# A change to a kernel

A Trainium2 kernel in raw Bass. Each change is traced through the code before it is run; then its result is given, and at the end why.

## The kernel

This version passes the check below. Parts that the changes do not touch are left out, as marked.

~~~python
from contextlib import ExitStack
import concourse.bass as bass
from concourse import mybir
P = 128
F32 = mybir.dt.float32
ALU = mybir.AluOpType
ACT = mybir.ActivationFunctionType
AX = mybir.AxisListType
EPS = 1e-5
def mamba_layer(nc, x, in_proj_w, conv_w, conv_b, x_proj_w, dt_proj_w, dt_proj_b, A_log, D, out_proj_w,
                ln_g, ln_b, W1, W2, w1_turned, w2_turned, bc_scratch, x_all, x_mid):
    B, L, DM = x.shape
    DIN, N = A_log.shape
    R = x_proj_w.shape[1] - 2 * N
    TAPS = conv_w.shape[1]
    T = B * L
    BLOCKS = T // P
    C = 512
    CHUNKS = T // C
    SEQ_CHUNKS = L // C
    CB = C // P
    HALVES = DIN // P
    S, DG = 4, 32
    Q = P // DG
    G = HALVES * Q
    J = N // S
    K = G * J
    DA_RING, H_RING = 8, 16
    UZ = 3
    PAD = TAPS - 1
    EARLY = 2 * CB
    assert DM == P and N == S * J and K % H_RING == 0 and 2 * N + R <= P
    with ExitStack() as ctx:
        def sb(name, shape):
            return ctx.enter_context(nc.sbuf_tensor(name, shape, F32))
        def bank(name):
            return ctx.enter_context(nc.psum_tensor(name, [P, C], F32))
        def sem(name):
            return ctx.enter_context(nc.semaphore(name))
        win = sb("win", [P, 2 * DIN])
        w_tap = sb("w_tap", [P, TAPS, DIN])
        conv_b_half = sb("conv_b_half", [P, HALVES])
        w_xproj = sb("w_xproj", [P, HALVES, P])
        w_dt = sb("w_dt", [P, DIN])
        dt_bias = sb("dt_bias", [P, HALVES])
        a_log = sb("a_log", [P, HALVES, N])
        a_neg = sb("a_neg", [P, HALVES, N])
        a_rep = sb("a_rep", [P, G, J])
        d_skip = sb("d_skip", [P, HALVES])
        w_out = sb("w_out", [P, HALVES, DM])
# ... lines 51 to 56 stand in the diff
        stats = sb("stats", [P, BLOCKS, 6])
        mv = sb("mv", [P, BLOCKS, 2])
        var_eps = sb("var_eps", [P, BLOCKS])
        neg_half = sb("neg_half", [P, BLOCKS])
        rstd = sb("rstd", [P, BLOCKS])
        var2 = sb("var2", [P, BLOCKS])
# ... lines 63 to 68 stand in the diff
        ln = sb("ln", [P, HALVES, C])
        relu = sb("relu", [P, HALVES, C])
        e = sb("e", [P, HALVES, C])
        u = sb("u", [P, UZ, HALVES, C])
        zg = sb("zg", [P, UZ, HALVES, C])
        w = sb("w", [P, 2, HALVES, C])
        delta = sb("delta", [P, HALVES, C])
        conv_rep = delta[:, :, :].rearrange("p h t -> p (h t)").rearrange("p (d k) -> p d k", k=TAPS)
        delta_rep = sb("delta_rep", [P, G, C])
        bc = sb("bc", [P, C])
        bc_rep = sb("bc_rep", [P, 2, 2 * J, C])
        da = sb("da", [P, DA_RING, C])
        h = sb("h", [P, H_RING, C])
        carry = sb("carry", [P, CHUNKS + B, K])
        yg = sb("yg", [P, HALVES, C])
        base = sb("base", [P, CB, P])
        w_ps = [bank("w_ps0"), bank("w_ps1")]
        dbu = [bank("dbu0"), bank("dbu1")]
        y_ps = [bank("y_ps0"), bank("y_ps1")]
        pa = [bank("pa0"), bank("pa1")]
        x_in = [sem(f"x_in{i}") for i in range(BLOCKS // 8)]
        weights_in = sem("weights_in")
# ... lines 91 to 98 stand in the diff
        zeroed = sem("zeroed")
        wtap_ready = sem("wtap_ready")
        aneg_ready = sem("aneg_ready")
        arep_mm = sem("arep_mm")
        arep_ready = sem("arep_ready")
        stats_done = sem("stats_done")
        aggr_done = sem("aggr_done")
# ... lines 106 to 109 left out
        norm_ready = sem("norm_ready")
        halfbias_ready = sem("halfbias_ready")
        xh_ready = sem("xh_ready")
        tr_done = sem("tr_done")
# ... lines 114 to 117 left out
        zmm_done = sem("zmm_done")
# ... lines 119 to 125 left out
        dact_done = sem("dact_done")
# ... lines 127 to 131 left out
        delta_ready = sem("delta_ready")
        w_ready = sem("w_ready")
        drep_landed = [sem(f"drep_landed{gr}") for gr in range(G)]
        wrep_ready = sem("wrep_ready")
        exp_done = sem("exp_done")
        mul_done = sem("mul_done")
        scan_done = sem("scan_done")
# ... lines 139 to 145 stand in the diff
        x1_done = sem("x1_done")
        mid_out = sem("mid_out")
        ts_done = sem("ts_done")
        gather_step = sem("gather_step")
        consts_ready = sem("consts_ready")
# ... lines 151 to 159 stand in the diff
            return f + f // SEQ_CHUNKS
        def xn_cols(f, shift):
            return at(f * C + (f // SEQ_CHUNKS) * PAD + shift, C)
        def walk(eng, body):
            body(0, first=True, second=True, finish=False)
            with eng.Fori(1, CHUNKS - 2) as f:
                body(f, first=True, second=True, finish=True)
            body(CHUNKS - 2, first=False, second=True, finish=True)
            body(CHUNKS - 1, first=False, second=False, finish=True)
        block = ctx.enter_context(nc.Block())
        @block.sync
        def _(sp):
            x_v = x.rearrange("b (n p) d -> p (b n) d", p=P)
            for i in range(BLOCKS // 8):
                sp.dma_start(x_all[:, 8 * i:8 * i + 8, :], x_v[:, 8 * i:8 * i + 8, :]).then_inc(x_in[i], 16)
            sp.wait_ge(zeroed, 1)
# ... lines 176 to 185 stand in the diff
                    sp.wait_ge(bcrep_landed, 64 * n)
                sp.dma_start(bc_scratch, bc[0:2 * N, :]).then_inc(scr_written, 16)
                sp.wait_ge(scr_written, 16 * n + 16)
                if not isinstance(n, int) or n >= 2:
                    sp.wait_ge(consts_ready, 1)
                    sp.wait_ge(mul_done, K * n - K)
                    sp.wait_ge(hc_done, K * n - K)
                src = bc_scratch.rearrange("(j s) t -> s j t", s=S)
                for st in range(S):
                    dst = bc_rep[DG * st:DG * st + DG, at(n % 2, 1), :, :].rearrange("p o j t -> p (o j) t")
                    sp.dma_start(dst, src[st:st + 1, :, :].broadcast_to([DG, 2 * J, C])).then_inc(bcrep_landed, 16)
            def delta_replicate(n):
                sp.wait_ge(consts_ready, 1)
                sp.wait_ge(delta_ready, n + 1)
                for gr in range(G):
                    half, q = divmod(gr, Q)
                    if not isinstance(n, int) or n >= 1:
                        sp.wait_ge(exp_done, K * n - K + J * gr + J)
                    for st in range(S):
                        sp.dma_start(delta_rep[DG * st:DG * st + DG, gr, :],
# ... lines 206 to 218 stand in the diff
                sp.dma_start(x_mid.rearrange("b (n p) d -> p (b n) d", p=P), x_all[:, :, :]).then_inc(mid_out, 16)
                sp.wait_ge(mid_out, 16)
        @block.gpsimd
        def _(pool):
            g = nc.gpsimd
            g.memset(w_xproj[:, :, :], 0.0)
            g.memset(w_dt[:, :], 0.0).then_inc(zeroed, 1)
            g.memset(neg_half[:, :], -0.5)
            g.memset(ident[:, :], 0.0)
# ... lines 228 to 230 left out
            for b in range(B):
                last = g.memset(xn_t[:, b * (PAD + L):b * (PAD + L) + PAD], 0.0)
            last.then_inc(iota_done, 1)
            pool.wait_ge(iota_done, 1)
            g.affine_select(out=ident[:, :], in_=ident[:, :], compare_op=ALU.not_equal, fill=1.0, base=0,
# ... lines 236 to 240 left out
            for st in range(S):
                g.affine_select(out=gather[:, :], in_=gather[:, :], compare_op=ALU.not_equal, fill=1.0, base=-DG * st,
                                pattern=[[-1, DG]], channel_multiplier=1).then_inc(gather_step, 1)
                pool.wait_ge(gather_step, st + 1)
            g.memset(started[:, :], 0.0).then_inc(consts_ready, 1)
            def inverse_roots(part, lo, hi):
                pool.wait_ge(vareps_ready, part + 1)
                g.tensor_tensor(rstd[:, lo:hi], var_eps[:, lo:hi], neg_half[:, lo:hi], ALU.pow).then_inc(rstd_ready, 1)
                pool.wait_ge(var2_ready, part + 1)
                g.tensor_tensor(rstd2[:, lo:hi], var2[:, lo:hi], neg_half[:, lo:hi], ALU.pow).then_inc(rstd2_ready, 1)
            inverse_roots(0, 0, EARLY)
            pool.wait_ge(weights_in, 16 * WEIGHT_LOADS)
            for k in range(TAPS):
                last = g.tensor_tensor(w_tap[:, k, :], win[:, 0:DIN], conv_rep[:, :, k], ALU.mult)
            last.then_inc(wtap_ready, 1)
            inverse_roots(1, EARLY, BLOCKS)
            def softplus_sum(n):
# ... lines 258 to 260 left out
                g.tensor_tensor(flat, ln[:, :, :], flat, ALU.subtract).then_inc(d1_done, 1)
                pool.wait_ge(d1_done, n + 1)
                g.tensor_tensor(flat, flat, e[:, :, :], ALU.add).then_inc(d2_done, 1)
                pool.wait_ge(d2_done, n + 1)
                g.tensor_tensor(flat, flat, relu[:, :, :], ALU.add).then_inc(delta_ready, 1)
            softplus_sum(0)
            def body(f, first, second, finish):
                for gr in range(G):
                    if gr == 2 and second:
                        softplus_sum(f + 1)
                    pool.wait_ge(scan_done, K * f + J * gr + J)
                    at0 = (J * gr) % H_RING
                    g.tensor_copy(carry[:, at(slot(f) + 1, 1), J * gr:J * gr + J].rearrange("p o k -> p (o k)"),
                                  h[:, at0:at0 + J, C - 1]).then_inc(carry_saved, J)
                    pool.wait_ge(consts_ready, 1)
                    pool.wait_ge(carry_saved, K * f + J * gr + J)
                    if gr == 0:
                        pool.wait_ge(bcrep_landed, 64 * f + 64)
                    for j in range(J):
                        hk = h[:, at0 + j, :]
                        c_rep = bc_rep[:, at(f % 2, 1), J + j, :].rearrange("p o t -> p (o t)")
                        g.tensor_tensor(hk, hk, c_rep, ALU.mult).then_inc(hc_done, 1)
            walk(pool, body)
# ... lines 284 to 299 stand in the diff
                    last = v.bn_stats(stats[:, i, :], x_all[:, i, :])
                last.then_inc(stats_done, 1)
                dve.wait_ge(stats_done, part + 1)
                for i in range(lo, hi):
                    last = v.bn_aggr(mv[:, i, :], stats[:, i, :])
# ... lines 305 to 334 stand in the diff
                dve.wait_ge(uact_done, 2 * n + 2)
                v.scalar_tensor_tensor(out=chunk_copy(u, n), in0=chunk_copy(zg, n), scalar=1.0, in1=chunk_copy(u, n),
                                       op0=ALU.add, op1=ALU.mult).then_inc(u_ready, 1)
            def silu_z(n):
                for half in range(HALVES):
                    z = zg[:, at(n % UZ, 1), half, :].rearrange("p o t -> p (o t)")
                    dve.wait_ge(zact_done, 2 * n + half + 1)
                    v.scalar_tensor_tensor(out=z, in0=z, scalar=1.0, in1=pa[half][:, :],
                                           op0=ALU.add, op1=ALU.mult).then_inc(zg_done, 1)
            def log1p_grid(n):
                dve.wait_ge(e_ready, n + 1)
                if not isinstance(n, int) or n >= 1:
                    for gr in range(G):
                        dve.wait_ge(drep_landed[gr], 16 * S * n)
                    dve.wait_ge(w_ready, n)
                v.tensor_scalar(delta[:, :, :], e[:, :, :], 1.0, 1.0, ALU.add, ALU.subtract).then_inc(g_ready, 1)
            def delta_u(n):
                dve.wait_ge(delta_ready, n + 1)
                v.tensor_tensor(w[:, at(n % 2, 1), :, :].rearrange("p o h t -> p (o h) t"), delta[:, :, :],
                                u[:, at(n % UZ, 1), :, :].rearrange("p o h t -> p (o h) t"), ALU.mult).then_inc(w_ready, 1)
            def gate(f, half):
# ... lines 356 to 373 stand in the diff
                    dve.wait_ge(wrep_ready, G * f + gr + 1)
                if k == 0:
                    dve.wait_ge(bcrep_landed, 64 * f + 64)
                if not isinstance(f, int) or K * f + k >= 2:
                    dve.wait_ge(scan_done, K * f + k - 1)
                v.tensor_tensor(dbu[k % 2][:, :], w_ps[gr % 2][:, :],
                                bc_rep[:, at(f % 2, 1), j, :].rearrange("p o t -> p (o t)"),
                                ALU.mult).then_inc(mul_done, 1)
            def scan(f, k):
                gr, j = divmod(k, J)
                dve.wait_ge(exp_done, K * f + k + 1)
# ... lines 385 to 419 stand in the diff
                        gate(f, 0)
                    if first and k == 30:
                        silu_z(f + 2)
                    mul(f, k)
                    mul(f, k + 1)
                    scan(f, k)
# ... lines 426 to 432 stand in the diff
            act.dma_start(win[:, :], in_proj_w).then_inc(weights_in, 16)
            act.dma_start(delta[:, :, :].rearrange("p h t -> p (h t)"),
                          conv_w.rearrange("(o d) k -> o (d k)", o=1).broadcast_to([P, DIN * TAPS])).then_inc(weights_in, 16)
            for dst, src in ((conv_b_half, conv_b), (dt_bias, dt_proj_b), (d_skip, D)):
                for half in range(HALVES):
                    act.dma_start(dst[:, half:half + 1], src[P * half:P * half + P].rearrange("(p o) -> p o", o=1))\
                       .then_inc(weights_in, 16)
            act.dma_start(a_log[:, :, :], A_log.rearrange("(h p) n -> p h n", p=P)).then_inc(weights_in, 16)
            act.dma_start(w_out[:, :, :], out_proj_w.rearrange("(h p) n -> p h n", p=P)).then_inc(weights_in, 16)
            act.dma_start(g_col[:, :], ln_g.rearrange("(p o) -> p o", o=1)).then_inc(weights_in, 16)
# ... lines 443 to 449 stand in the diff
                             bias=b_col[:, :]).then_inc(xn_ready, 1)
            def tanh_u(n, half):
                pre = u[:, at(n % UZ, 1), half, :].rearrange("p o t -> p (o t)")
                th = zg[:, at(n % UZ, 1), half, :].rearrange("p o t -> p (o t)")
                act.wait_ge(consts_ready, 1)
                act.wait_ge(umm_done, 2 * n + half + 1)
                if not isinstance(n, int) or n >= UZ:
                    act.wait_ge(yg_done, 2 * (n - UZ) + half + 1)
                a.activation(pre, pa[1 - half][:, :], ACT.Identity, scale=0.5, bias=conv_b_half[:, half:half + 1])
                a.activation(th, pa[1 - half][:, :], ACT.Tanh, scale=0.5,
                             bias=conv_b_half[:, half:half + 1]).then_inc(uact_done, 1)
            def tanh_z(n, half):
                act.wait_ge(consts_ready, 1)
                act.wait_ge(zmm_done, 2 * n + half + 1)
                act.wait_ge(u_ready, n + 1)
                a.activation(zg[:, at(n % UZ, 1), half, :].rearrange("p o t -> p (o t)"), pa[half][:, :],
                             ACT.Tanh, scale=0.5).then_inc(zact_done, 1)
            def bc_out(n):
                act.wait_ge(xpmm_done, n + 1)
                if not isinstance(n, int) or n >= 1:
                    act.wait_ge(scr_written, 16 * n)
                    act.wait_ge(dmm_done, 2 * n)
                a.activation(bc[:, :], pa[1][:, :], ACT.Identity).then_inc(bc_ready, 1)
            def softplus_parts(n):
                for half in range(HALVES):
                    act.wait_ge(dmm_done, 2 * n + half + 1)
                    if half == 0 and (not isinstance(n, int) or n >= 1):
                        act.wait_ge(delta_ready, n)
                    a.activation(ln[:, half, :], pa[1 - half][:, :], ACT.Abs, bias=dt_bias[:, half:half + 1])
                    a.activation(relu[:, half, :], pa[1 - half][:, :], ACT.Relu,
                                 bias=dt_bias[:, half:half + 1]).then_inc(dact_done, 1)
                act.wait_ge(dact_done, 2 * n + 2)
                a.activation(e[:, :, :], ln[:, :, :], ACT.Exp, scale=-1.0).then_inc(e_ready, 1)
                act.wait_ge(e_ready, n + 1)
# ... lines 484 to 495 stand in the diff
                    act.wait_ge(drep_landed[gr], 16 * S * f + 16 * S)
                if not isinstance(f, int) or K * f + k >= DA_RING:
# ... lines 498 to 504 stand in the diff
            tanh_z(0, 1)
            bc_out(0)
            norm_out(1)
            softplus_parts(0)
            tanh_u(1, 0)
# ... lines 510 to 526 stand in the diff
                        norm_out(f + 2)
                    if second and k == 9:
                        softplus_parts(f + 1)
                    if finish and k == 13:
                        base_out(f - 1)
                    if first and k == 16:
# ... lines 533 to 543 stand in the diff
            def transpose_x(n):
                pe.wait_ge(xh_ready, n + 1)
                if not isinstance(n, int) or n >= 1:
                    pe.wait_ge(zg_done, 2 * n - 1)
                for b in range(CB):
                    last = t.transpose(pa[0][:, P * b:P * b + P], xh[:, b, :], ident[:, :])
                last.then_inc(tr_done, 1)
            def project_u(n, half):
                pe.wait_ge(xn_ready, n + 1)
                if not isinstance(n, int) or n >= 1:
                    pe.wait_ge(dact_done, 2 * n + half - 1)
                for k in range(TAPS):
                    last = t.matmul(pa[1 - half][:, :], w_tap[:, k, P * half:P * half + P], xn_t[:, xn_cols(n, k)],
                                    start=(k == 0), stop=(k == TAPS - 1))
                last.then_inc(umm_done, 1)
            def project_z(n):
                pe.wait_ge(uact_done, 2 * n + 2)
                for half in range(HALVES):
                    if half == 1 and (not isinstance(n, int) or n >= 3):
                        pe.wait_ge(x1_done, n - 2)
                    t.matmul(pa[half][:, :], win[:, DIN + P * half:DIN + P * half + P], xn_t[:, xn_cols(n, PAD)],
                             start=True, stop=True).then_inc(zmm_done, 1)
            def project_bc_dt(n):
                pe.wait_ge(u_ready, n + 1)
                pe.wait_ge(zg_done, 2 * n + 2)
                for half in range(HALVES):
                    last = t.matmul(pa[1][:, :], w_xproj[:, half, :],
                                    u[:, at(n % UZ, 1), half, :].rearrange("p o t -> p (o t)"),
                                    start=(half == 0), stop=(half == HALVES - 1))
                last.then_inc(xpmm_done, 1)
            def project_delta(n, first):
                pe.wait_ge(bc_ready, n + 1)
                for half in range(HALVES):
                    if half == 1 and first:
                        pe.wait_ge(xn_ready, n + 2)
                    t.matmul(pa[1 - half][:, :], w_dt[:, P * half:P * half + P], bc[:, :],
                             start=True, stop=True).then_inc(dmm_done, 1)
            def spread_w(f, gr):
                half, q = divmod(gr, Q)
                if gr == 0:
                    pe.wait_ge(w_ready, f + 1)
                if not isinstance(f, int) or f >= 1 or gr >= 2:
                    pe.wait_ge(mul_done, K * f + J * gr - J)
                t.matmul(w_ps[gr % 2][:, :], spread[:, q, :], w[:, at(f % 2, 1), half, :].rearrange("p o t -> p (o t)"),
                         start=True, stop=True).then_inc(wrep_ready, 1)
# ... lines 589 to 619 stand in the diff
            project_delta(0, first=True)
# ... lines 621 to 636 stand in the diff
                        spread_w(f, gr + 1)
                    elif second:
                        spread_w(f + 1, 0)
                    if second and gr == 0:
                        project_bc_dt(f + 1)
                        if first:
                            transpose_x(f + 2)
                        project_delta(f + 1, first)
                    if finish and gr == 1:
                        sum_states(f - 1, 3)
                    if first and gr == 2:
                        project_u(f + 2, 0)
                    if first and gr == 4:
                        project_u(f + 2, 1)
                    if finish and gr == 4:
                        if first:
                            pe.wait_ge(uact_done, 2 * f + 5)
                        elif second:
                            pe.wait_ge(dact_done, 2 * f + 3)
                        else:
                            pe.wait_ge(x1_done, f - 1)
                        project_out(f - 1)
                    if gr >= 3 and gr % 2:
# ... lines 660 to 665 stand in the diff
            project_out(CHUNKS - 1)
def expert_layer(nc, x_ext, centroids, gamma, beta, W1, b1, W2, b2, w1_turned, w2_turned, x_rows, out):
    F32, I32, BF16 = mybir.dt.float32, mybir.dt.int32, mybir.dt.bfloat16
    U32 = mybir.dt.uint32
    E, F, D = W1.shape
    BLOCKS = x_ext.shape[1]
    T = BLOCKS * P
    EXT = x_ext.shape[2]
    MEAN, SCALE_N, SCALE_B, SHIFT_B, ALPHA = range(D, D + 5)
    MAX_TILES = (T + E * (P - 1)) // P
    FC = F // P
    W1_AT, W2_AT, B2_AT = 0, F, 2 * F
    B1_AT = B2_AT + D
    GAMMA_AT, BETA_AT = B1_AT + FC, B1_AT + FC + 1
    REC = BETA_AT + 1
    CB = 512 // P
    CHUNKS = BLOCKS // CB
# ... lines 683 to 686 left out
    with ExitStack() as ctx:
        def sb(name, shape, dt=F32):
            return ctx.enter_context(nc.sbuf_tensor(name, shape, dt))
        def sem(name):
            return ctx.enter_context(nc.semaphore(name))
# ... lines 692 to 697 left out
        before = sb("before", [P, P])
# ... lines 699 to 723 left out
        first = sb("first", [P, BLOCKS])
# ... lines 725 to 820 left out
        def _(sp):
# ... lines 822 to 824 left out
            sp.dma_start(record[:, :, W1_AT:W1_AT + F], w1_turned).then_inc(weights_landed, 16)
            sp.dma_start(record[:, :, W2_AT:W2_AT + F], w2_turned).then_inc(weights_landed, 16)
# ... lines 827 to 848 left out
        def _(pool):
# ... lines 850 to 859 left out
            g.iota(io_c[:, :], [[1, BLOCKS]], base=-UNUSED // P, channel_multiplier=0).then_inc(setup_done, 1)
# ... lines 861 to 865 left out
            for part in range(2):
                some = slice(BLOCKS // 2 * part, BLOCKS // 2 * (part + 1))
                pool.wait_ge(fvar_done, part + 1)
                g.tensor_tensor(f_rstd[:, some], f_var[:, some], f_half[:, some], ALU.pow).then_inc(frstd_done, 1)
            for part in range(2):
                some = slice(BLOCKS // 2 * part, BLOCKS // 2 * (part + 1))
                pool.wait_ge(fvar2_done, part + 1)
# ... lines 873 to 895 left out
        def _(dve):
            v = nc.vector
            halves = [slice(BLOCKS // 2 * part, BLOCKS // 2 * (part + 1)) for part in range(2)]
            for part, some in enumerate(halves):
# ... lines 900 to 902 left out
                dve.wait_ge(fst_done, part + 1)
# ... lines 904 to 906 left out
                dve.wait_ge(fmv_done, part + 1)
                v.tensor_scalar(f_var[:, some], f_mv[:, some, 1], EPS, None, ALU.add).then_inc(fvar_done, 1)
                v.tensor_copy(x_ext[:, some, MEAN], f_mv[:, some, 0])
            for part, some in enumerate(halves):
                dve.wait_ge(frstd_done, part + 1)
# ... lines 912 to 916 left out
            for part, some in enumerate(halves):
                v.tensor_tensor(f_var2[:, some], f_mv[:, some, 1], f_rstd[:, some], ALU.mult).then_inc(fv1, 1)
                v.tensor_scalar(x_ext[:, some, SCALE_B], f_rstd[:, some], 1.0, None, ALU.add).then_inc(fscale_done, 1)
                v.scalar_tensor_tensor(out=x_ext[:, some, SHIFT_B], in0=f_mv[:, some, 0], scalar=-1.0, in1=f_rstd[:, some],
                                       op0=ALU.mult, op1=ALU.mult).then_inc(fscale_done, 1)
                dve.wait_ge(fv1, 2 * part + 1)
                v.tensor_tensor(f_var2[:, some], f_var2[:, some], f_rstd[:, some], ALU.mult).then_inc(fv1, 1)
                dve.wait_ge(fv1, 2 * part + 2)
                v.tensor_scalar(f_var2[:, some], f_var2[:, some], EPS, None, ALU.add).then_inc(fvar2_done, 1)
# ... lines 926 to 941 left out
            dve.wait_ge(score_done, CHUNKS)
# ... lines 943 to 954 left out
            for part, some in enumerate(halves):
                dve.wait_ge(frstd2_done, part + 1)
                v.tensor_tensor(x_ext[:, some, SCALE_N], f_rstd[:, some], f_rstd2[:, some], ALU.mult).then_inc(fsn_done, 1)
# ... lines 958 to 976 left out
            v.scalar_tensor_tensor(out=place_at[:, :], in0=tile_at[:, :], scalar=-float(P), in1=slot_f[:, :],
                                   op0=ALU.mult, op1=ALU.add).then_inc(place_step, 1)
# ... lines 979 to 982 left out
            v.tensor_scalar(carried[:, :, 0, :], is_tile[:, :, :], part_of[:, 0:1], None, ALU.mult).then_inc(parts_carried, 1)
# ... lines 984 to 1001 left out
            def normalise(i, u):
                dve.wait_ge(rows_in[u], 16 * (i // RING) + 16)
                if not isinstance(i, int) or i >= 2:
                    dve.wait_ge(xt_done, i - 1)
                v.tensor_scalar(xhat[:, u % 2, :], rows[:, u, 0:D], rows[:, u, MEAN:MEAN + 1], rows[:, u, SCALE_N:SCALE_N + 1],
                                ALU.subtract, ALU.mult).then_inc(xhat_ready, 1)
# ... lines 1008 to 1015 left out
            def finish(i, u):
                dve.wait_ge(mm2_done, i + 1)
                v.tensor_tensor(y2[:, u % 2, :], bk[6 + u % 2][:, 0:D], now[:, u, B2_AT:B2_AT + D],
                                ALU.add).then_inc(y2_ready, 1)
# ... lines 1020 to 1023 left out
                v.scalar_tensor_tensor(out=done_rows[:, u, :], in0=y2[:, u % 2, :], scalar=rows[:, u, ALPHA:ALPHA + 1],
                                       in1=base2[:, u % 2, :], op0=ALU.mult, op1=ALU.add).then_inc(done_ready, 1)
# ... lines 1026 to 1036 left out
        def _(act):
            a = nc.scalar
            for i, src in enumerate((centroids, gamma, beta)):
                act.dma_start(small_in[:, i, :], src).then_inc(small_landed, 16)
# ... lines 1041 to 1043 left out
            a.activation(record[:, :, BETA_AT], bk[7][:, 2 * E:3 * E], ACT.Identity).then_inc(smallt_ready, 1)
# ... lines 1045 to 1047 left out
            for c in range(CHUNKS):
# ... lines 1049 to 1051 left out
                a.activation(feats_t[:, c % 2, :], bk[4 + c % 2][:, :], ACT.Identity).then_inc(ftev_done, 1)
            act.wait_ge(route, 3)
            a.activation(neg_exp[:, :], best[:, :], ACT.Exp, scale=-1.0).then_inc(negexp_done, 1)
            def to_columns(i, u):
# ... lines 1056 to 1059 left out
                a.activation(xhat_t[:, u % 2, :], bk[u % 2][:, 0:P], ACT.Identity, scale=now[:, u, GAMMA_AT:GAMMA_AT + 1],
                             bias=now[:, u, BETA_AT:BETA_AT + 1]).then_inc(xtev_done, 1)
            def residual(i, u):
                act.wait_ge(rows_in[u], 16 * (i // RING) + 16)
                if not isinstance(i, int) or i >= 2:
                    act.wait_ge(done_ready, i - 1)
                a.activation(base2[:, u % 2, :], rows[:, u, 0:D], ACT.Identity,
                             scale=rows[:, u, SCALE_B:SCALE_B + 1], bias=rows[:, u, SHIFT_B:SHIFT_B + 1]).then_inc(base2_ready, 1)
            def relu(i, u):
# ... lines 1069 to 1071 left out
                for c in range(FC // 2):
                    last = a.activation(hidden_t[:, u % 2, P * c:P * c + P], bk[2 + u % 2][:, P * c:P * c + P], ACT.Relu,
                                        bias=now[:, u, B1_AT + c:B1_AT + c + 1])
# ... lines 1075 to 1083 left out
        def _(pe):
# ... lines 1085 to 1091 left out
            t.transpose(bk[3][:, 0:E * FC], b1_in[:, :], f_ident[0:E * FC, 0:E * FC]).then_inc(b1t_done, 1)
# ... lines 1093 to 1159 left out
def program(nc, mamba_inputs, ffn_inputs, out):
    x = mamba_inputs[0]
    T, DM = x.shape[0] * x.shape[1], x.shape[2]
    EXT = DM + 5
    bc_scratch = nc.dram_tensor("bc_scratch", (32, 512), F32, kind="Internal").ap()
    x_rows = nc.dram_tensor("x_rows", (T, EXT), F32, kind="Internal").ap()
    E, F, D = ffn_inputs[3].shape
    w1_turned = nc.dram_tensor("w1_turned", (D, E, F), F32, kind="Internal").ap()
    w2_turned = nc.dram_tensor("w2_turned", (D, E, F), F32, kind="Internal").ap()
# ... lines 1169 to 1174 left out
def kernel(**inputs):
# ... lines 1176 to 1180 left out
    def declare(name):
        a = _np.ascontiguousarray(inputs[name])
        arrays["in_" + name] = a
        return nc.dram_tensor("in_" + name, a.shape, F32, kind="ExternalInput").ap()
# ... lines 1185 to 1191 left out
~~~

## The check

Each version is built for the chip and then run in the instruction-level simulator with its race detector on. The run must end, and the outputs must be finite and agree with the reference within bounds. A version can fail by a data race, a semaphore race, a deadlock, NaN or inf, wrong values, a read of memory that it has not written, or a refusal by the build. The simulator fills memory that was never written with NaN and refuses most reads of bytes that still belong to an earlier tile.

## Change 1, to the kernel above

~~~diff
--- before.py
+++ after.py
@@ -51,6 +51,7 @@
         g_col = sb("g_col", [P, 1])
         b_col = sb("b_col", [P, 1])
         ident = sb("ident", [P, P])
+        d_diag = sb("d_diag", [P, HALVES, P])
         spread = sb("spread", [P, Q, P])
         gather = sb("gather", [P, DG])
         started = sb("started", [P, 1])
@@ -63,6 +64,7 @@
         rstd2 = sb("rstd2", [P, BLOCKS])
         scale_n = sb("scale_n", [P, BLOCKS])
         scale_b = sb("scale_b", [P, BLOCKS])
+        shift_n = sb("shift_n", [P, BLOCKS])
         shift_b = sb("shift_b", [P, BLOCKS])
         xh = sb("xh", [P, CB, P])
         xn_t = sb("xn_t", [P, B * (PAD + L)])
@@ -91,8 +93,7 @@
         w1_in = sem("w1_in")
         w2_in = sem("w2_in")
         wtr_done = sem("wtr_done")
-        w1ev_done = sem("w1ev_done")
-        w2ev_done = sem("w2ev_done")
+        wev_done = sem("wev_done")
         w1_out = sem("w1_out")
         w2_out = sem("w2_out")
         iota_done = sem("iota_done")
@@ -139,7 +140,7 @@
         carry_saved = sem("carry_saved")
         hc_done = sem("hc_done")
         nsum_done = sem("nsum_done")
-        yv_done = sem("yv_done")
+        ddiag_ready = sem("ddiag_ready")
         yg_done = sem("yg_done")
         op_done = sem("op_done")
         base_ready = sem("base_ready")
@@ -151,9 +152,11 @@
         WEIGHT_LOADS = 9 + 3 * HALVES
         E, F, _ = W1.shape
         FC = F // P
-        assert F == C and E == 2 * J and H_RING == 2 * E
-        w1_stage = bc_rep[:, 1, :, :]
-        w2_stage = h[:, E:2 * E, :]
+        assert F == C and E == 2 * J and CHUNKS % 2 == 0
+        w1_stage = bc_rep[:, 0, :, :]
+        w2_stage = xn_t[:, 0:E * F].rearrange("p (e f) -> p e f", e=E)
+        def turned_in(gr):
+            return range(3 * (gr - 2), min(3 * (gr - 1), 2 * E)) if gr >= 2 else ()
         def at(i, n):
             return bass.ds(i, n)
         def slot(f):
@@ -176,10 +179,6 @@
             sp.dma_start(w_xproj[:, :, 0:2 * N], x_proj_w[:, R:].rearrange("(h p) n -> p h n", p=P)).then_inc(weights_in, 16)
             sp.dma_start(w_xproj[:, :, 2 * N:2 * N + R], x_proj_w[:, 0:R].rearrange("(h p) n -> p h n", p=P)).then_inc(weights_in, 16)
             sp.dma_start(w_dt[2 * N:2 * N + R, :], dt_proj_w).then_inc(weights_in, 16)
-            sp.wait_ge(weights_in, 16 * WEIGHT_LOADS)
-            sp.dma_start(w1_stage.rearrange("p e (c d) -> p e c d", c=FC),
-                         W1.rearrange("e (c p) d -> p e c d", p=P)).then_inc(w1_in, 16)
-            sp.dma_start(w2_stage, W2.rearrange("e d f -> d e f")).then_inc(w2_in, 16)
             def bc_replicate(n):
                 sp.wait_ge(bc_ready, n + 1)
                 if not isinstance(n, int) or n >= 1:
@@ -206,13 +205,23 @@
                                      delta[DG * q:DG * q + DG, half, :]).then_inc(drep_landed[gr], 16)
             bc_replicate(0)
             delta_replicate(0)
-            sp.wait_ge(w1_out, 16)
             def body(f, first, second, finish):
                 if second:
                     sp.wait_ge(consts_ready, 1)
                     bc_replicate(f + 1)
                     delta_replicate(f + 1)
             walk(sp, body)
+            sp.wait_ge(zmm_done, 2 * CHUNKS)
+            sp.dma_start(w2_stage, W2.rearrange("e d f -> d e f")).then_inc(w2_in, 16)
+            sp.wait_ge(mul_done, K * (CHUNKS - 1))
+            sp.wait_ge(hc_done, K * (CHUNKS - 1))
+            sp.dma_start(w1_stage.rearrange("p e (c d) -> p e c d", c=FC),
+                         W1.rearrange("e (c p) d -> p e c d", p=P)).then_inc(w1_in, 16)
+            sp.wait_ge(wev_done, E)
+            sp.dma_start(w2_turned, w2_stage).then_inc(w2_out, 16)
+            sp.wait_ge(wev_done, 2 * E)
+            sp.dma_start(w1_turned, w1_stage).then_inc(w1_out, 16)
+            sp.wait_ge(w1_out, 16)
             sp.wait_ge(w2_out, 16)
             sp.wait_ge(x1_done, CHUNKS)
             if x_mid is not None:
@@ -284,16 +293,7 @@
         @block.vector
         def _(dve):
             v = nc.vector
-            def normalise(n):
-                if not isinstance(n, int) or n >= 1:
-                    dve.wait_ge(tr_done, n)
-                for b in range(CB):
-                    m = mv[:, at(n * CB + b, 1), 0]
-                    sc = scale_n[:, at(n * CB + b, 1)]
-                    last = v.tensor_scalar(xh[:, b, :], x_all[:, at(n * CB + b, 1), :].rearrange("p o d -> p (o d)"),
-                                           m, sc, ALU.subtract, ALU.mult)
-                last.then_inc(xh_ready, 1)
-            def statistics(part, lo, hi):
+            def variances(part, lo, hi):
                 for i in range(lo, hi):
                     if i % 8 == 0:
                         dve.wait_ge(x_in[i // 8], 16)
@@ -305,30 +305,34 @@
                 last.then_inc(aggr_done, 1)
                 dve.wait_ge(aggr_done, part + 1)
                 v.tensor_scalar(var_eps[:, lo:hi], mv[:, lo:hi, 1], EPS, None, ALU.add).then_inc(vareps_ready, 1)
+            def inner_variances(part, lo, hi):
                 dve.wait_ge(rstd_ready, part + 1)
                 v.tensor_tensor(scale_n[:, lo:hi], mv[:, lo:hi, 1], rstd[:, lo:hi], ALU.mult).then_inc(ts_done, 1)
-                dve.wait_ge(ts_done, 2 * part + 1)
+                dve.wait_ge(ts_done, 3 * part + 1)
                 v.tensor_tensor(var2[:, lo:hi], scale_n[:, lo:hi], rstd[:, lo:hi], ALU.mult).then_inc(ts_done, 1)
-                dve.wait_ge(ts_done, 2 * part + 2)
+                dve.wait_ge(ts_done, 3 * part + 2)
                 v.tensor_scalar(var2[:, lo:hi], var2[:, lo:hi], EPS, None, ALU.add).then_inc(var2_ready, 1)
                 v.tensor_scalar(scale_b[:, lo:hi], rstd[:, lo:hi], 1.0, None, ALU.add)
                 v.scalar_tensor_tensor(out=shift_b[:, lo:hi], in0=mv[:, lo:hi, 0], scalar=-1.0, in1=rstd[:, lo:hi],
                                        op0=ALU.mult, op1=ALU.mult)
+            def norm_factors(part, lo, hi):
                 dve.wait_ge(rstd2_ready, part + 1)
-                v.tensor_tensor(scale_n[:, lo:hi], rstd[:, lo:hi], rstd2[:, lo:hi], ALU.mult).then_inc(norm_ready, 1)
-                dve.wait_ge(norm_ready, part + 1)
-            statistics(0, 0, EARLY)
-            normalise(0)
+                v.tensor_tensor(scale_n[:, lo:hi], rstd[:, lo:hi], rstd2[:, lo:hi], ALU.mult).then_inc(ts_done, 1)
+                dve.wait_ge(ts_done, 3 * part + 3)
+                v.scalar_tensor_tensor(out=shift_n[:, lo:hi], in0=mv[:, lo:hi, 0], scalar=-1.0, in1=scale_n[:, lo:hi],
+                                       op0=ALU.mult, op1=ALU.mult).then_inc(norm_ready, 1)
+            variances(0, 0, EARLY)
+            inner_variances(0, 0, EARLY)
+            norm_factors(0, 0, EARLY)
             dve.wait_ge(weights_in, 16 * WEIGHT_LOADS)
             v.tensor_scalar(conv_b_half[:, :], conv_b_half[:, :], 0.5, None, ALU.mult).then_inc(halfbias_ready, 1)
             dve.wait_ge(aneg_ready, 1)
             v.tensor_scalar(a_neg[:, :, :], a_neg[:, :, :], -1.0, None, ALU.mult).then_inc(aneg_ready, 1)
-            dve.wait_ge(arep_mm, 1)
-            for gr in range(G):
-                for st in range(S):
-                    src = dbu[0][DG * st:DG * st + DG, N * gr:N * gr + N].rearrange("p (j s) -> p j s", s=S)
-                    last = v.tensor_copy(a_rep[DG * st:DG * st + DG, gr, :], src[:, :, st])
-            last.then_inc(arep_ready, 1)
+            dve.wait_ge(consts_ready, 1)
+            for half in range(HALVES):
+                last = v.tensor_scalar(d_diag[:, half, :], ident[:, :], d_skip[:, half:half + 1], None, ALU.mult)
+            last.then_inc(ddiag_ready, 1)
+            variances(1, EARLY, BLOCKS)
             def chunk_copy(buf, n):
                 return buf[:, at(n % UZ, 1), :, :].rearrange("p o h t -> p (o h t)")
             def silu_u(n):
@@ -356,18 +360,9 @@
                 dve.wait_ge(nsum_done, 4 * f + 2 * half + 2)
                 if half == 0 and (not isinstance(f, int) or f >= 1):
                     dve.wait_ge(op_done, f)
-                v.scalar_tensor_tensor(out=yg[:, half, :], in0=u[:, at(f % UZ, 1), half, :].rearrange("p o t -> p (o t)"),
-                                       scalar=d_skip[:, half:half + 1], in1=y_ps[half][:, :],
-                                       op0=ALU.mult, op1=ALU.add).then_inc(yv_done, 1)
-                dve.wait_ge(yv_done, 2 * f + half + 1)
-                v.scalar_tensor_tensor(out=yg[:, half, :], in0=yg[:, half, :], scalar=0.5,
+                v.scalar_tensor_tensor(out=yg[:, half, :], in0=y_ps[half][:, :], scalar=0.5,
                                        in1=zg[:, at(f % UZ, 1), half, :].rearrange("p o t -> p (o t)"),
                                        op0=ALU.mult, op1=ALU.mult).then_inc(yg_done, 1)
-            def residual(f):
-                dve.wait_ge(op_done, f + 1)
-                dve.wait_ge(base_ready, f + 1)
-                v.tensor_tensor(x_all[:, at(f * CB, CB), :], pa[1][:, :].rearrange("p (b d) -> p b d", b=CB),
-                                base[:, :, :], ALU.add).then_inc(x1_done, 1)
             def mul(f, k):
                 gr, j = divmod(k, J)
                 if j == 0:
@@ -385,35 +380,32 @@
                 dve.wait_ge(mul_done, K * f + k + 1)
                 if k % 8 == 0 and (not isinstance(f, int) or 4 * f + k // 8 >= 2):
                     dve.wait_ge(nsum_done, 4 * f + k // 8 - 1)
-                if isinstance(f, int) and f == 0 and k == E:
-                    dve.wait_ge(w2_out, 16)
                 if j == 0 and (not isinstance(f, int) or f >= 1):
                     dve.wait_ge(carry_saved, K * f - K + J * gr + J)
                 v.tensor_tensor_scan(h[:, k % H_RING, :], da[:, k % DA_RING, :], dbu[k % 2][:, :],
                                      carry[:, at(slot(f), 1), k], ALU.mult, ALU.add).then_inc(scan_done, 1)
             silu_u(0)
+            inner_variances(1, EARLY, BLOCKS)
             silu_z(0)
-            normalise(1)
-            statistics(1, EARLY, BLOCKS)
+            dve.wait_ge(arep_mm, 1)
+            for gr in range(G):
+                for st in range(S):
+                    src = dbu[0][DG * st:DG * st + DG, N * gr:N * gr + N].rearrange("p (j s) -> p j s", s=S)
+                    last = v.tensor_copy(a_rep[DG * st:DG * st + DG, gr, :], src[:, :, st])
+            last.then_inc(arep_ready, 1)
+            norm_factors(1, EARLY, BLOCKS)
             log1p_grid(0)
             silu_u(1)
             silu_z(1)
-            for e_ in range(E):
-                dve.wait_ge(wtr_done, 2 * e_ + 2)
-                v.tensor_copy(w2_stage[:, e_, :], y_ps[1][:, :]).then_inc(w2ev_done, 1)
             delta_u(0)
             def body(f, first, second, finish):
                 for k in range(0, K, 2):
-                    if first and k == 0:
-                        normalise(f + 2)
                     if second and k == 8:
                         log1p_grid(f + 1)
                     if finish and k == 10:
                         gate(f - 1, 1)
                     if second and k == 22:
                         delta_u(f + 1)
-                    if finish and k == 22:
-                        residual(f - 1)
                     if first and k == 24:
                         silu_u(f + 2)
                     if k == 26:
@@ -426,7 +418,6 @@
                     scan(f, k + 1)
             walk(dve, body)
             gate(CHUNKS - 1, 1)
-            residual(CHUNKS - 1)
         @block.scalar
         def _(act):
             a = nc.scalar
@@ -443,7 +434,16 @@
             act.dma_start(b_col[:, :], ln_b.rearrange("(p o) -> p o", o=1)).then_inc(weights_in, 16)
             act.wait_ge(weights_in, 16 * WEIGHT_LOADS)
             a.activation(a_neg[:, :, :], a_log[:, :, :], ACT.Exp).then_inc(aneg_ready, 1)
-            act.wait_ge(halfbias_ready, 1)
+            def normalise(n):
+                act.wait_ge(consts_ready, 1)
+                act.wait_ge(norm_ready, 1 if isinstance(n, int) and n < 2 else 2)
+                if not isinstance(n, int) or n >= 1:
+                    act.wait_ge(tr_done, n)
+                for b in range(CB):
+                    i = n * CB + b
+                    last = a.activation(xh[:, b, :], x_all[:, at(i, 1), :].rearrange("p o d -> p (o d)"), ACT.Identity,
+                                        scale=scale_n[:, at(i, 1)], bias=shift_n[:, at(i, 1)])
+                last.then_inc(xh_ready, 1)
             def norm_out(n):
                 act.wait_ge(tr_done, n + 1)
                 a.activation(xn_t[:, xn_cols(n, PAD)], pa[0][:, :], ACT.Identity, scale=g_col[:, :],
@@ -484,12 +484,17 @@
                 a.activation(ln[:, :, :], e[:, :, :], ACT.Ln, bias=1.0).then_inc(ln_ready, 1)
             def base_out(f):
                 if not isinstance(f, int) or f >= 1:
-                    act.wait_ge(x1_done, f)
+                    act.wait_ge(op_done, f)
                 for b in range(CB):
                     i = f * CB + b
                     last = a.activation(base[:, b, :], x_all[:, at(i, 1), :].rearrange("p o d -> p (o d)"), ACT.Identity,
                                         scale=scale_b[:, at(i, 1)], bias=shift_b[:, at(i, 1)])
                 last.then_inc(base_ready, 1)
+            def x1_out(f):
+                act.wait_ge(consts_ready, 1)
+                act.wait_ge(op_done, f + 1)
+                a.activation(x_all[:, at(f * CB, CB), :], pa[1][:, :].rearrange("p (b d) -> p b d", b=CB),
+                             ACT.Identity).then_inc(x1_done, 1)
             def exp_tile(f, k):
                 gr, j = divmod(k, J)
                 if j == 0:
@@ -498,7 +503,10 @@
                     act.wait_ge(scan_done, K * f + k - DA_RING + 1)
                 a.activation(da[:, k % DA_RING, :], delta_rep[:, gr, :], ACT.Exp,
                              scale=a_rep[:, gr, j:j + 1]).then_inc(exp_done, 1)
+            normalise(0)
             norm_out(0)
+            normalise(1)
+            act.wait_ge(halfbias_ready, 1)
             tanh_u(0, 0)
             tanh_u(0, 1)
             tanh_z(0, 0)
@@ -510,17 +518,19 @@
             tanh_u(1, 1)
             tanh_z(1, 0)
             tanh_z(1, 1)
-            for e_ in range(E):
-                act.wait_ge(wtr_done, 2 * e_ + 1)
-                a.activation(w1_stage[:, e_, :], y_ps[0][:, :], ACT.Identity).then_inc(w1ev_done, 1)
-            act.wait_ge(w1ev_done, E)
-            act.dma_start(w1_turned, w1_stage).then_inc(w1_out, 16)
-            act.wait_ge(w2ev_done, E)
-            act.dma_start(w2_turned, w2_stage).then_inc(w2_out, 16)
             act.wait_ge(arep_ready, 1)
+            def turned_out(n):
+                act.wait_ge(wtr_done, n + 1)
+                stage = w2_stage if n < E else w1_stage
+                a.activation(stage[:, n % E, :], pa[0][:, :], ACT.Identity).then_inc(wev_done, 1)
             def body(f, first, second, finish):
                 for k in range(K):
                     exp_tile(f, k)
+                    if not second:
+                        for gr in range(G):
+                            for n in turned_in(gr):
+                                if k == min(J * gr + 6 + n % 3, K - 1):
+                                    turned_out(n)
                     if second and k == 5:
                         bc_out(f + 1)
                     if first and k == 5:
@@ -533,11 +543,14 @@
                         tanh_u(f + 2, 0)
                     if first and k == 24:
                         tanh_u(f + 2, 1)
+                    if finish and k == 26:
+                        x1_out(f - 1)
                     if first and k == 30:
                         tanh_z(f + 2, 0)
                         tanh_z(f + 2, 1)
             walk(act, body)
             base_out(CHUNKS - 1)
+            x1_out(CHUNKS - 1)
         @block.tensor
         def _(pe):
             t = nc.tensor
@@ -589,31 +602,38 @@
             def sum_states(f, pair):
                 half = pair // 2
                 pe.wait_ge(hc_done, K * f + 8 * pair + 8)
-                if pair % 2 == 0 and (not isinstance(f, int) or f >= 1):
-                    pe.wait_ge(yv_done, 2 * f - 1 + half)
+                if pair % 2 == 0:
+                    if isinstance(f, int) and f == 0:
+                        pe.wait_ge(ddiag_ready, 1)
+                    else:
+                        pe.wait_ge(yg_done, 2 * f - 1 + half)
+                    t.matmul(y_ps[half][:, :], d_diag[:, half, :], u[:, at(f % UZ, 1), half, :].rearrange("p o t -> p (o t)"),
+                             start=True, stop=False)
                 for j in range(J):
                     for i in range(2):
                         q = 2 * (pair % 2) + i
                         k = J * (2 * pair + i) + j
                         last = t.matmul(y_ps[half][DG * q:DG * q + DG, :], gather[:, :], h[:, k % H_RING, :],
-                                        start=(j == 0), stop=(j == J - 1))
+                                        start=False, stop=(j == J - 1))
                 last.then_inc(nsum_done, 1)
             def project_out(f):
+                pe.wait_ge(base_ready, f + 1)
+                t.matmul(pa[1][:, :], ident[:, :], base[:, :, :].rearrange("p b d -> p (b d)"), start=True, stop=False)
                 pe.wait_ge(yg_done, 2 * f + 2)
                 for b in range(CB):
                     for half in range(HALVES):
                         last = t.matmul(pa[1][:, P * b:P * b + P], yg[:, half, P * b:P * b + P], w_out[:, half, :],
-                                        start=(half == 0), stop=(half == HALVES - 1))
+                                        start=False, stop=(half == HALVES - 1))
                 last.then_inc(op_done, 1)
             pe.wait_ge(consts_ready, 1)
             transpose_x(0)
+            pe.wait_ge(wtap_ready, 1)
+            project_u(0, 0)
+            project_u(0, 1)
             pe.wait_ge(aneg_ready, 2)
             for gr in range(G):
                 last = t.matmul(dbu[0][:, N * gr:N * gr + N], spread[:, gr % Q, :], a_neg[:, gr // Q, :], start=True, stop=True)
             last.then_inc(arep_mm, 1)
-            pe.wait_ge(wtap_ready, 1)
-            project_u(0, 0)
-            project_u(0, 1)
             project_z(0)
             project_bc_dt(0)
             transpose_x(1)
@@ -621,16 +641,19 @@
             project_u(1, 0)
             project_u(1, 1)
             project_z(1)
-            pe.wait_ge(w1_in, 16)
-            pe.wait_ge(w2_in, 16)
-            for n in range(2 * E):
-                src = w1_stage if n % 2 == 0 else w2_stage
-                if n >= 2:
-                    pe.wait_ge((w1ev_done, w2ev_done)[n % 2], n // 2)
+            spread_w(0, 0)
+            def turn(n):
+                if n == 0:
+                    pe.wait_ge(w2_in, 16)
+                    pe.wait_ge(dact_done, 2 * CHUNKS)
+                else:
+                    pe.wait_ge(wev_done, n)
+                if n == E:
+                    pe.wait_ge(w1_in, 16)
+                stage = w2_stage if n < E else w1_stage
                 for c in range(FC):
-                    last = t.transpose(y_ps[n % 2][:, P * c:P * c + P], src[:, n // 2, P * c:P * c + P], ident[:, :])
+                    last = t.transpose(pa[0][:, P * c:P * c + P], stage[:, n % E, P * c:P * c + P], ident[:, :])
                 last.then_inc(wtr_done, 1)
-            spread_w(0, 0)
             def body(f, first, second, finish):
                 for gr in range(G):
                     if gr + 1 < G:
@@ -660,6 +683,9 @@
                         sum_states(f, (gr - 3) // 2)
                     if first and gr == 6:
                         project_z(f + 2)
+                    if not second:
+                        for n in turned_in(gr):
+                            turn(n)
             walk(pe, body)
             sum_states(CHUNKS - 1, 3)
             pe.wait_ge(x1_done, CHUNKS - 1)
~~~

### Trace

1. The diff, in order.
- Buffers: `d_diag` [P, 2, P] and `shift_n` are new.
- Semaphores: `w1ev_done`/`w2ev_done` become `wev_done`; `yv_done` goes; `ddiag_ready` is new.
- `w1_stage` is now `bc_rep` slot 0, `w2_stage` is part of `xn_t`; `turned_in` spreads 2E turns over groups.
- SP: W1/W2 loads move behind the walk, and the turned stores move to SP.
- DVE: `normalise` and `residual` go; `statistics` splits in three; `d_diag` is built; `gate` becomes one op; the `a_rep` copy moves; body calls `normalise(f + 2)` and `residual(f - 1)` go.
- ACT: defs `normalise`, `x1_out`, `turned_out`; `base_out` waits `op_done`; calls in prelude and body.
- PE: `d_diag` and `ident` matmuls seed `y_ps` and `pa[1]`; `turn` moves to the last body; `a_rep` matmuls move behind `project_u(0, *)`.

2. Sizes. `bc_scratch` has 32 rows, so N = 16; S = 4 gives J = 4. The assert `E == 2 * J` gives E = 8. `H_RING == 2 * E` in the old assert agrees with 16. HALVES follows from DIN = 256 if G = 8 (the body uses gr up to 7 and k up to 30), so K = 32. SBUF grows by 1 KiB for `d_diag` plus 4·BLOCKS bytes, with nothing released. The total cannot be formed, since B and L are not printed; growth is small.

3. Statistics on DVE. `ts_done` counts 1, 2, 3 for part 0 and 4, 5, 6 for part 1; the waits are `3 * part + 1`, `+ 2`, `+ 3`. Does `scale_n` get overwritten while the inner variance still reads it? The read is the `var2` op with the second `ts_done`, and DVE waits `3 * part + 2` before going on. `shift_n` reads `scale_n` behind `ts_done` 3, and `norm_ready` rises after it. Pool issues `inverse_roots(1, ...)` behind `wtap_ready`, while DVE asks for its result only after `silu_u(0)`, which needs `project_u(0, *)`, which needs `wtap_ready`. No cycle there.

4. ACT prelude. `normalise(0)` waits `consts_ready` 1 and `norm_ready` 1, covering blocks 0 to EARLY−1 = 2·CB−1, so chunks 0 and 1. It writes `xh` and raises `xh_ready` to 1. PE `transpose_x(0)` waits 1, raises `tr_done` to 1. `norm_out(0)` waits that. `normalise(1)` waits `tr_done` 1 before it overwrites `xh`, and raises `xh_ready` to 2. Scale and bias are [P, 1] operands, which the Trainium skill's ScalarE page allows per partition: (x·s) + (−mean·s) is the same normalisation. Closed.

5. PE prelude. `arep_mm` now comes after `project_u(0, 1)`; DVE waits it after `silu_z(0)`, whose z matmuls PE issues after `arep_mm`. `aneg_ready` 2 comes from DVE before `silu_u(0)`. No cycle. The copies out of `dbu[0]` precede every `mul` on DVE and `arep_ready` gates ACT's first `exp_tile`. `transpose_x(1)` waits `xh_ready` 2 and `zg_done` 1; both arrive. `project_delta(0, first=True)` waits `xn_ready` 2 from `norm_out(1)`, which ACT issues after `bc_out(0)`. The prelude runs through to `spread_w(0, 0)`.

6. First loop trip, body(0, first=True, second=True, finish=False), on PE. At gr = 0: `spread_w(0, 1)`, then `project_bc_dt(1)`, which waits `u_ready` 2 and `zg_done` 4; DVE issues `silu_u(1)` and `silu_z(1)` before its body. Then `if first: transpose_x(f + 2)` is `transpose_x(2)`, with `pe.wait_ge(xh_ready, n + 1)`, so `xh_ready` must be 3.

7. Who raises `xh_ready` to 3? The old source was DVE's `if first and k == 0: normalise(f + 2)`; the diff removes it together with the DVE function. The new `normalise` is defined inside the ACT block, with a branch for a loop variable (`norm_ready` 2 when n is not an int below 2). Is it called in ACT's body? The new body reads `exp_tile(f, k)`, the `turned_out` loop, `bc_out(f + 1)` at k = 5, then `if first and k == 5:`. The old hunk covers lines 510 to 526 (3 context, 7 removed, 7 context = 17), so it ends on that `if`. The next printed line, 527, is `norm_out(f + 2)`; then `softplus_parts(f + 1)` at 9, `base_out(f - 1)` at 13 and `if first and k == 16:`, six lines to 532. The next hunk starts with `tanh_u(f + 2, 0)` and adds to the body only `x1_out(f - 1)` at 26. No line of the body is unseen, and `normalise(f + 2)` is absent.

8. Could an omitted part hold the call? The ACT stretch from 443 on is wholly in hunks and printed lines, and the name is local to that block. Pool's omitted lines, 258 to 260 among them, belong to its setup and `softplus_sum`; `xh` writers shown are only ACT's two calls. So `xh_ready` ends at 2.

9. Consequence. PE stops at `transpose_x(2)` before `project_delta(1, True)`. ACT at k = 5 issues `bc_out(1)` and then `norm_out(2)`, which waits `tr_done` 3; only `transpose_x(2)` would give that. ACT stops. DVE then runs out of `exp_done`, and Pool and SP follow. Nothing later frees PE.

10. Remaining places. `y_ps`: the `d_diag` matmul with `start=True` clears all four quadrants of the bank and the gathers add onto it; `yg_done` `2 * f - 1 + half` covers the old reader. `u` stays until `yg_done` in `tanh_u`. `d_diag` is written behind `consts_ready` and `weights_in`, and read behind `ddiag_ready`.

11. `pa[1]` in `project_out(f - 1)`: `uact_done` 2f+5 frees the bank, `base_ready` f comes from ACT's k = 13, and the ident product gives base[p, b, d] at column 128·b + d, the layout of the projection. `project_z(f + 2)` half 1 waits `x1_done` f, raised by `x1_out(f - 1)` at k = 26, before `tanh_z` at k = 30. The turns in the last body chain through `wev_done`; they are never reached.

12. Weighing. The seed in `y_ps` and the prelude order close. The missing third `normalise` does not: PE and ACT wait for each other in the very first body on every schedule, and no race or unwritten read was found in front of it. The forecast is a hang.

Verdict before the run: it deadlocks (chance of passing: 3 in 100).

### Result

The version deadlocked.

~~~text
DeadlockException: Deadlock detected!
simulate(): machine quiescent with 8 timeline(s) still parked — deadlock:
  The program has branches, so an instruction said to be still to come may never run.
  Core 0: PE is stuck at I-2903 (EventSemaphore, just before kernel.py:562): xh_ready (Sem125) is 2 and must be >= 3. Everything found on this core that adds to it has run; ACT I-2168 (Activation, kernel.py:444) is the last in program order.
  Core 0: PL is stuck at I-406 (EventSemaphore, just before kernel.py:282): scan_done (Sem158) is 6 and must be >= 8. DVE I-984 (TensorScalarPtr, kernel.py:385) would add 1, but comes 1 instruction after I-983, where DVE is stuck; 121 more instructions would add to it.
  Core 0: ACT is stuck at I-2230 (Activation, kernel.py:449): tr_done (Sem126) is 2 and must be >= 3. PE I-2907 (Matmult, kernel.py:562) would add 1, but comes 4 instructions after I-2903, where PE is stuck; 1 more instruction would add to it.
  Core 0: SP is stuck at I-112 (EventSemaphore, just before kernel.py:204): delta_ready (Sem145) is 1 and must be >= 2. PL I-420 (TensorTensor, kernel.py:274) would add 1, but comes 10 instructions after I-406, where PL is stuck; 2 more instructions would add to it.
  Core 0: DVE is stuck at I-983 (EventSemaphore, just before kernel.py:385): exp_done (Sem156) is 6 and must be >= 7. ACT I-2231 (Activation, kernel.py:504) would add 1, but comes 1 instruction after I-2230, where ACT is stuck; 121 more instructions would add to it.
~~~

## Why change 1 failed

Another version passed the same check. Against the failing version (the hunks that bear on the fault; 7 others are left out):

~~~diff
--- before.py
+++ after.py
@@ -531,6 +533,12 @@
                             for n in turned_in(gr):
                                 if k == min(J * gr + 6 + n % 3, K - 1):
                                     turned_out(n)
+                    if first and k == 1:
+                        normalise(f + 2)
+                    if k == 7:
+                        skip(f, 0)
+                    if k == 19:
+                        skip(f, 1)
                     if second and k == 5:
                         bc_out(f + 1)
                     if first and k == 5:
~~~

The deciding rule comes from the code and the message: `transpose_x(n)` waits `xh_ready` n + 1, and only a `normalise` call raises it.

The change moved `normalise` from DVE to ACT and removed DVE's `if first and k == 0: normalise(f + 2)`. On ACT it calls only `normalise(0)` and `normalise(1)`, so `xh_ready` ends at 2.

In the first body, at gr 0, PE issues `transpose_x(f + 2)` with f = 0 and waits for 3. The message says "Everything found on this core that adds to it has run". The rest follows:
- ACT issues `exp_tile` for k 0 to 5, then `norm_out(2)` at k = 5 waits `tr_done` 3 behind the stopped PE.
- `exp_done` stays at 6, so DVE's scan of k = 6 waits for 7.
- `scan_done` stays at 6, so Pool waits for 8 before it can reach `softplus_sum(1)`.
- `delta_ready` stays at 1, so SP waits for 2.

The repair adds `if first and k == 1:` with `normalise(f + 2)` to ACT's body, ahead of `norm_out(f + 2)` at k = 5. For f = 0 its waits are met by the preludes: `consts_ready` 1 by Pool, `norm_ready` 2 by DVE and `tr_done` 2 by PE. This cures the fault, since the missing increment and data now exist.

A chip would be harmed too (not run): the Trainium skill's page on debugging hangs lists unsatisfiable semaphore waits as a hang cause.

The trace in hindsight. The forecast was right. Step 7 decided it: it counted the hunk lines and showed that ACT's body had no unseen line in which `normalise(f + 2)` could stand. Steps 6, 8 and 9 gave the stalled waits that the message prints: `xh_ready` 2 against 3, and `tr_done` waiting for 3.

Step 12 is false where it says "PE and ACT wait for each other": ACT waits for PE, but PE waits for an increment that no remaining instruction makes.

Step 8 inferred what Pool's left-out lines hold; the message settles that doubt. Steps 10 and 11 on `y_ps` and `pa[1]` are not settled, because the run stopped in the first body before either of them ran.

To carry over. When a producer moves to another engine, check that every old call site, the one inside the loop included, has a counterpart there, and count its increments against the largest value a consumer awaits.
